# Attention pipeline step: order of the value-weighted sum and the next pair's projections, with their PSUM bank assignments

A Trainium2 kernel in raw Bass, reviewed for correctness before it was run.

## The reference

~~~python
import numpy as np
import jax
import jax.numpy as jnp
def _softmax(x, axis=-1):
    return jax.nn.softmax(x, axis=axis)
def _gelu(x):
    return jax.nn.gelu(x, approximate=True)
def _silu(x):
    return jax.nn.silu(x)
def _sigmoid(x):
    return jax.nn.sigmoid(x)
def _layernorm(x, axis=-1, eps=1e-05):
    m = jnp.mean(x, axis=axis, keepdims=True)
    v = jnp.var(x, axis=axis, keepdims=True)
    return (x - m) / jnp.sqrt(v + eps)
def _scatter_add(tgt, idx, src, axis=0):
    return tgt.at[idx].add(src)
def _segment_sum(src, seg, n):
    return jax.ops.segment_sum(src, seg, n)
kernel_name = 'mk_prb_d1_jaxref_r4_65ac6d'
def setup_inputs(seed: int=0):
    np.random.seed(seed)
    _w = jnp.asarray
    def _L0_attn_setup():
        import jax, jax.numpy as jnp
        import numpy as np
        HEADS = 8
        DIM_HEAD = 64
        SCALE = DIM_HEAD ** (-0.5)
        key = jax.random.key(seed)
        k1, k2, k3 = jax.random.split(key, 3)
        B, N, D = (2, 512, 256)
        dim_inner = HEADS * DIM_HEAD
        x = jax.random.normal(k1, (B, N, D), dtype=jnp.float32)
        W_qkv = jax.random.normal(k2, (6 * dim_inner, D), dtype=jnp.float32) * 0.02
        W_out = jax.random.normal(k3, (D, dim_inner), dtype=jnp.float32) * 0.02
        return {'x': x, 'W_qkv': W_qkv, 'W_out': W_out}
    _L0_attn_in = _L0_attn_setup()
    def _L0_ffn_setup():
        import jax, jax.numpy as jnp
        import numpy as np
        DIM = 256
        HIDDEN = 768
        SCALE = 1.0 / 127.0
        def _dequant(w_int, dtype):
            return w_int.astype(dtype) * jnp.asarray(SCALE, dtype)
        key = jax.random.key(seed)
        k_x, k_g, k_u, k_d = jax.random.split(key, 4)
        x = jax.random.normal(k_x, (4, 512, DIM), dtype=jnp.float32)
        w_gate = jax.random.randint(k_g, (HIDDEN, DIM), -127, 128, dtype=jnp.int32)
        w_up = jax.random.randint(k_u, (HIDDEN, DIM), -127, 128, dtype=jnp.int32)
        w_down = jax.random.randint(k_d, (DIM, HIDDEN), -127, 128, dtype=jnp.int32)
        return {'x': x, 'w_gate': w_gate, 'w_up': w_up, 'w_down': w_down}
    _L0_ffn_in = _L0_ffn_setup()
    _d = {'L0_attn_x': _L0_attn_in['x'], 'L0_attn_W_qkv': _L0_attn_in['W_qkv'], 'L0_attn_W_out': _L0_attn_in['W_out'], 'L0_ffn_w_gate': _L0_ffn_in['w_gate'], 'L0_ffn_w_up': _L0_ffn_in['w_up'], 'L0_ffn_w_down': _L0_ffn_in['w_down']}
    _x0 = _d['L0_attn_x']
    _d['L0_attn_x'] = jax.random.normal(jax.random.fold_in(jax.random.key(seed), 1), (8, 512, 256), dtype=_x0.dtype)
    del _x0
    return _d
def reference(L0_attn_x, L0_attn_W_qkv, L0_attn_W_out, L0_ffn_w_gate, L0_ffn_w_up, L0_ffn_w_down):
    def _L0_attn_ref(x, W_qkv, W_out):
        import jax, jax.numpy as jnp
        import numpy as np
        HEADS = 8
        DIM_HEAD = 64
        SCALE = DIM_HEAD ** (-0.5)
        B, N, D = x.shape
        h, d = (HEADS, DIM_HEAD)
        qkvs = x @ W_qkv.T
        qkvs = qkvs.reshape(B, N, 6, h, d)
        qkvs = jnp.transpose(qkvs, (2, 0, 3, 1, 4))
        qu, ku, vu, qc, kc, vc = qkvs
        qu_s = qu * SCALE
        qc_s = qc * SCALE
        neg = -jnp.finfo(x.dtype).max
        causal_mask = jnp.triu(jnp.ones((N, N), dtype=bool), 1)
        term1 = jnp.einsum('bhid,bhjd->bhij', qc_s, vu)
        term1 = jnp.where(causal_mask, 0.0, term1)
        lookahead = jax.nn.sigmoid(jnp.einsum('bhid,bhjd->bhij', qu_s, ku))
        lookahead = jnp.where(causal_mask, lookahead, 0.0)
        Su = jnp.einsum('bhij,bhkj->bhik', term1, lookahead)
        Sc = jnp.einsum('bhid,bhjd->bhij', qc_s, kc)
        scores = Sc - jax.nn.silu(Su)
        scores = jnp.where(causal_mask, neg, scores)
        attn = jax.nn.softmax(scores, axis=-1)
        out = jnp.einsum('bhij,bhjd->bhid', attn, vc)
        out = jnp.transpose(out, (0, 2, 1, 3)).reshape(B, N, h * d)
        return out @ W_out.T
    def _L0_ffn_ref(x, w_gate, w_up, w_down):
        import jax, jax.numpy as jnp
        import numpy as np
        DIM = 256
        HIDDEN = 768
        SCALE = 1.0 / 127.0
        def _dequant(w_int, dtype):
            return w_int.astype(dtype) * jnp.asarray(SCALE, dtype)
        wg = _dequant(w_gate, x.dtype)
        wu = _dequant(w_up, x.dtype)
        wd = _dequant(w_down, x.dtype)
        gate = jnp.einsum('bsd,hd->bsh', x, wg)
        up = jnp.einsum('bsd,hd->bsh', x, wu)
        h = jax.nn.silu(gate) * up
        return jnp.einsum('bsh,dh->bsd', h, wd)
    x = L0_attn_x
    xn = _layernorm(x, axis=-1)
    x = x + _L0_attn_ref(xn, L0_attn_W_qkv, L0_attn_W_out) + _L0_ffn_ref(xn, L0_ffn_w_gate, L0_ffn_w_up, L0_ffn_w_down)
    return x
_drawn_inputs = setup_inputs
def setup_inputs(seed=0):
    import zlib
    import numpy as np
    out = dict(_drawn_inputs(seed))
    spreads = {}
    factors = {'L0_attn_W_qkv': 58.509, 'L0_attn_W_out': 57.19}
    for name, (base, spread) in spreads.items():
        noise = np.random.default_rng([zlib.crc32(name.encode()), seed]).standard_normal(out[name].shape)
        drawn = base * np.exp(spread * noise) if base else spread * noise
        out[name] = jnp.asarray(drawn.astype(out[name].dtype))
    for name, factor in factors.items():
        out[name] = (out[name] * factor).astype(out[name].dtype)
    return out
~~~

## The kernel before

This version passed the check below.

Parts that the change does not touch are left out, as marked.

~~~python
import numpy as np
import concourse.bass as bass
from concourse import mybir
from contextlib import ExitStack
F32 = mybir.dt.float32
F32R = mybir.dt.float32r
I32 = mybir.dt.int32
ALU = mybir.AluOpType
ACT = mybir.ActivationFunctionType
P = 128
BATCH, SEQ, DIM = 8, 512, 256
HEADS, DH = 8, 64
INNER = HEADS * DH
HIDDEN = 768
KD = DIM // P
TT = SEQ // P
HT = HIDDEN // P
OT = INNER // P
PAIRS = HEADS // 2
EPS = 1e-5
QU, KU, VU, QC, KC, VC = range(6)
W_ORDER = (QU, KU, VU, VC, QC, KC)
TRI = 1280
GROUP = [(0, 512), (512, 512), (1024, 256)]
WIDE = {4: 0, 3: 512, 1: 896, 2: 1024}
ROWS = [(4,), (3, 1), (2,)]
HIGH, LOW = 0, 1
PRODUCTS = [(HIGH, HIGH), (HIGH, LOW), (LOW, HIGH)]
LOOK_SCALE = 1.0 / 16
SU_SCALE = 1.0 / 32
KC_FACTOR = -4.0
MASKED = 2.0 ** 100
INT_SCALE = 1.0 / 127.0
HIDDEN_SCALE = 0.5 * INT_SCALE ** 3
NO_SCORE = 3.0e38
class Shared:
    def __init__(self, nc, ctx):
        def sb(name, shape, dt):
            return ctx.enter_context(nc.sbuf_tensor(name, shape, dt))
# ... lines 40 to 48 left out
        self.o_stored = [ctx.enter_context(nc.semaphore(f"o_stored{i}")) for i in range(2)]
# ... lines 50 to 56 left out
class LayerNorm:
    def __init__(self, nc, ctx, tag, sh, first, ticks):
        self.sh, self.first, self.ticks = sh, first, ticks
        self.loaded, self.stats_done, self.agg_done, self.var_done, self.rstd_done, self.done = (
            ctx.enter_context(nc.semaphore(f"{tag}_{name}"))
# ... lines 62 to 91 left out
def prologue(nc, x, W_qkv, sh):
    ctx = ExitStack()
    with ctx:
        def sem(name):
            return ctx.enter_context(nc.semaphore(name))
        raw = ctx.enter_context(nc.sbuf_tensor("w_raw", [P, KD, 6 * INNER], F32))
        x_banks = [ctx.enter_context(nc.psum_tensor(f"x_bank{i}", [P, 512], F32)) for i in range(KD)]
        loaded = [sem(f"w_loaded{i}") for i in range(6)]
        zeroed = sem("w_zeroed")
        ident_ready = sem("w_ident_ready")
        high_done = sem("w_high_done")
        x_turned = sem("w_x_turned")
        x_high_done = sem("w_x_high_done")
        ticks = sem("w_ticks")
        norm = LayerNorm(nc, ctx, "w", sh, 0, ticks)
        block = ctx.enter_context(nc.Block())
        @block.sync
        def _(sp):
            norm.load(sp, x, 0)
            for t in W_ORDER:
                sp.dma_start(raw[:, :, t * INNER:(t + 1) * INNER],
                             W_qkv[:, t * INNER:(t + 1) * INNER].rearrange("(k p) c -> p k c", p=P)) \
                  .then_inc(loaded[t], 16)
        @block.gpsimd
        def _(pool):
            pool.memset(sh.ident[:, :], 0.0).then_inc(zeroed, 1)
            pool.memset(sh.minus_half[:, :], -0.5).then_inc(zeroed, 1)
            pool.wait_ge(zeroed, 2)
            pool.affine_select(out=sh.ident[:, :], in_=sh.ident[:, :], compare_op=ALU.not_equal, fill=1.0,
                               base=0, pattern=[[-1, P]], channel_multiplier=1).then_inc(ident_ready, 1)
            norm.take_rstd(pool, 0)
        @block.tensor
        def _(pe):
            pe.wait_ge(ident_ready, 1)
            pe.wait_ge(norm.done, 1)
            for c in range(KD):
                for i in range(TT):
                    last = pe.transpose(x_banks[c][:, i * P:(i + 1) * P],
                                        sh.xb[:, i, c * P:(c + 1) * P], sh.ident[:, :])
                last.then_inc(x_turned, 1)
        @block.scalar
        def _(act):
            for n, t in enumerate(W_ORDER):
                if n == 2:
                    for c in range(KD):
                        act.wait_ge(x_turned, c + 1)
                        act.activation(sh.xT[:, HIGH, c, :], x_banks[c][:, :], ACT.Copy).then_inc(x_high_done, 1)
                cols = slice(t * INNER, (t + 1) * INNER)
                act.wait_ge(loaded[t], 16)
                act.activation(sh.W[:, HIGH, :, cols], raw[:, :, cols], ACT.Copy,
                               scale=KC_FACTOR if t == KC else 1.0).then_inc(high_done, 1)
        @block.vector
        def _(dve):
            norm.take_stats(dve, 0)
            norm.scale(dve, 0)
            for n, t in enumerate(W_ORDER):
                if n == 2:
                    for c in range(KD):
                        dve.wait_ge(x_high_done, c + 1)
                        dve.tensor_tensor(sh.xT[:, LOW, c, :], x_banks[c][:, :], sh.xT[:, HIGH, c, :].bitcast(F32),
                                          ALU.subtract)
                cols = slice(t * INNER, (t + 1) * INNER)
                dve.wait_ge(high_done, n + 1)
                dve.scalar_tensor_tensor(sh.W[:, LOW, :, cols], raw[:, :, cols], KC_FACTOR if t == KC else 1.0,
                                         sh.W[:, HIGH, :, cols].bitcast(F32), ALU.mult, ALU.subtract)
FIRST, MIDDLE, LAST = range(3)
BANKS = 8
STEPS = PAIRS
LAST_G = BATCH * PAIRS - 1
PROJ_ORDER = [QU, KU, VU, QC, KC]
TURNS = [("L", 0, (0, 1)), ("L", 1, (2, 3)), ("L", 2, (4, 5)), ("T", 0, (6, 7)), ("T", 1, (0, 1)), ("T", 2, (2, 3)),
         ("O", 0, (4, 5)), ("proj", QU, (6,)), ("proj", KU, (7,)), ("proj", VU, (0,)), ("V", 0, (1,)),
         ("Sc", 0, (2, 3)), ("Sc", 1, (4, 5)), ("Sc", 2, (6, 7)), ("proj", QC, (0,)), ("proj", KC, (1,)),
         ("XT", 0, (2, 3)), ("Su", 0, (4, 5)), ("Su", 1, (6, 7)), ("PT", 0, (0, 1)), ("PT", 1, (2,)),
         ("PT", 2, (4, 5)), ("Su", 2, (6, 7))]
BANKS_OF = {(kind, n): banks for kind, n, banks in TURNS}
LAG = {"O": 2, "Sc": 1, "PT": 1, "proj": -1, "V": 0, "XT": 0}
def there(kind, step):
    g = step - LAG.get(kind, 0)
    if kind in ("proj", "V"):
        return step < LAST_G
    if kind == "XT":
        return step % STEPS == 2
    return 0 <= g <= LAST_G and (step <= LAST_G or kind in ("O", "Sc", "PT"))
def bank_history():
    held, before = {}, {}
    for kind, n in [("proj", QU), ("proj", KU), ("proj", VU), ("V", 0), ("proj", QC), ("proj", KC)]:
        held[BANKS_OF[kind, n][0]] = (kind, n, -1)
    for step in range(LAST_G + 3):
        for kind, n, banks in TURNS:
            if there(kind, step):
                old = [held[b] for b in banks if b in held]
                before[kind, n, step] = sorted(set((k, m, step - at) for k, m, at in old), key=str)
                held.update({b: (kind, n, step) for b in banks})
    for step in range(2 * STEPS, LAST_G - STEPS + 1):
        for kind, n, _ in TURNS:
            assert before.get((kind, n, step)) == before.get((kind, n, STEPS + step % STEPS)), (kind, n, step)
    return before
BEFORE = bank_history()
def attention(nc, x, w_gate, w_up, w_down, W_out, sh, heads_out):
    ctx = ExitStack()
    with ctx:
        def sb(name, shape, dt):
            return ctx.enter_context(nc.sbuf_tensor(name, shape, dt))
        def sem(name):
            return ctx.enter_context(nc.semaphore(name))
        ident, xb, xT = sh.ident, sh.xb, sh.xT
        qu_s = sb("qu_s", [P, 2, SEQ], F32R)
        ku_s = sb("ku_s", [P, 2, SEQ], F32R)
        vu_s = sb("vu_s", [P, 2, SEQ], F32R)
        qc_s = sb("qc_s", [P, 2, 2, SEQ], F32R)
        kc_s = sb("kc_s", [P, 2, 2, SEQ], F32R)
        v_s = sb("v_s", [P, 2, TT, 4, 2, DH], F32R)
        L_s = sb("L_s", [P, 2, 2, TRI], F32R)
        T_s = sb("T_s", [P, 2, 2, TRI], F32R)
        gate = sb("gate", [P, 2, TRI], F32)
        prob = sb("prob", [P, 2, TRI], F32)
        tanh_l = prob
        PT_s = sb("PT_s", [P, 2, 2, TRI], F32R)
        least = sb("least", [P, 2, 4], F32)
        total = sb("total", [P, 2, 4], F32)
        inv = sb("inv", [P, 2, 4], F32)
        o_low = sb("o_low", [DH, 2, SEQ], F32)
        o_s = sb("o_s", [P, 2, SEQ], F32)
        size = KD * HIDDEN
        int_gate = sb("int_gate", [P, size], I32)
        int_up = sb("int_up", [P, size], I32)
        raw_out = xb[:, :, :].rearrange("p n c -> p (n c)")
        low_max = sb("low_max", [P, 3], F32)
        low_row = sb("low_row", [1, 3 * P], F32)
        largest = sb("largest", [1, 1], F32)
        natural = [int_gate[:, :].bitcast(F32), int_up[:, :].bitcast(F32), int_gate[:, :].bitcast(F32), raw_out]
        placed = [v[:, :, :, :].rearrange("p a k c -> p a (k c)") for v in (sh.gate_w, sh.up_w, sh.down_w, sh.out_w)]
        double = [ctx.enter_context(nc.psum_tensor(f"X{i}", [P, 2, 512], F32)) for i in range(BANKS // 2)]
        L_filled = sem("L_filled")
        T_filled = sem("T_filled")
        o_filled = sem("o_filled")
        proj_filled = sem("proj_filled")
        v_filled = sem("v_filled")
        scores_filled = sem("scores_filled")
# ... lines 232 to 279 left out
        def emptied(kind, n, g, b):
# ... lines 281 to 284 left out
            if kind == "O":
                return o_copied, (g - 2) * 2 + 2
            if kind == "proj":
                return proj_low, proj_count(g + 1, n)
            if kind == "V":
# ... lines 290 to 308 left out
        def _(sp):
# ... lines 310 to 312 left out
            def store_o(g, par):
                sp.wait_ge(o_copied, 2 * g + 2)
                sp.sem_inc(ticks, 1)
                sp.dma_start(heads_out[bass.ds(g * P, P), :], o_s[:, par, :]).then_inc(o_stored[par], 16)
            def step(part, b, q, g, back1, back2, ahead):
                if q == 0:
                    if part != FIRST:
# ... lines 320 to 325 left out
                if part == LAST and q == 3:
# ... lines 327 to 329 left out
                    load_weight(2, int_gate[:, :], w_down)
                if back2:
                    store_o(g - 2, q % 2)
            batches(sp, lambda b, part: run_steps(b, part, step))
# ... lines 334 to 340 left out
        def _(pool):
# ... lines 342 to 360 left out
            def norm(g, j):
# ... lines 362 to 366 left out
                last.then_inc(prob_ready, 1)
            def step(part, b, q, g, back1, back2, ahead):
                mask_tanh(g, 0)
                mask_tanh(g, 1)
# ... lines 371 to 386 left out
        def _(pe):
# ... lines 388 to 413 left out
            def project(part, b, q, g, t):
                project_into(take_bank(part, b, g, "proj", t)[:, :], t, (q + 1) % PAIRS)
            def values_into(out, half, two):
                cols = slice(VC * INNER + half * 2 * P, VC * INNER + (half + 1) * 2 * P)
# ... lines 418 to 426 left out
            def look_ahead(part, b, g, j):
                if j == 0:
                    pe.wait_ge(proj_low, proj_count(g, KU))
                both = take_bank(part, b, g, "L", j)
                for w in ROWS[j]:
# ... lines 432 to 446 left out
                            rows = slice(h * DH, (h + 1) * DH)
                            last = pe.matmul(both[:, h, at:at + w * P], vu_s[rows, a, J * P:(J + 1) * P],
                                             qc_s[rows, q % 2, c, J * P:SEQ], start=(n == 0), stop=(n == 2))
                last.then_inc(T_filled, 1)
            def scores(part, b, q, g, j):
                if j == 0:
                    pe.wait_ge(proj_low, proj_count(g - 1, KC))
                par = (q - 1) % 2
                both = take_bank(part, b, g, "Sc", j)
                for w in ROWS[j]:
                    I, at = w - 1, WIDE[w] - GROUP[j][0]
                    for n, (a, c) in enumerate(PRODUCTS):
                        for h in range(2):
                            rows = slice(h * DH, (h + 1) * DH)
                            last = pe.matmul(both[:, h, at:at + w * P], qc_s[rows, par, a, I * P:(I + 1) * P],
                                             kc_s[rows, par, c, 0:w * P], start=(n == 0), stop=(n == 2))
                last.then_inc(scores_filled, 1)
            def sum_up(part, b, g, j):
                if j == 0:
                    pe.wait_ge(T_ready, after(g, 2))
                    pe.wait_ge(L_ready, after(g, 2))
                both = take_bank(part, b, g, "Su", j)
                for h in range(2):
                    for w in ROWS[j]:
                        I, at = w - 1, WIDE[w] - GROUP[j][0]
                        for J in range(I, -1, -1):
                            to = WIDE[TT - J] + (I - J) * P
                            for n, (a, c) in enumerate(PRODUCTS):
                                last = pe.matmul(both[:, h, at:at + (J + 1) * P], T_s[:, h, a, to:to + P],
                                                 L_s[:, h, c, WIDE[J + 1]:WIDE[J + 1] + (J + 1) * P],
                                                 start=(J == I and n == 0), stop=(J == 0 and n == 2))
                last.then_inc(Su_filled, 1)
            def turn_row(out, h, w):
                K = TT - w
                for I in range(K, TT):
                    last = pe.transpose(out[:, (I - K) * P:(I - K + 1) * P],
                                        prob[:, h, WIDE[I + 1] + K * P:WIDE[I + 1] + (K + 1) * P], ident[:, :])
                return last
            def turn_probs(part, b, g):
                pe.wait_ge(prob_ready, after(g - 1, 2))
                for n, h in ((0, 0), (1, None), (2, 1)):
                    tile = take_bank(part, b, g, "PT", n)
                    if n == 1:
                        turn_row(tile[:, 0:256], 0, 2)
                        last = turn_row(tile[:, 256:512], 1, 2)
                    else:
                        turn_row(tile[:, 0, 0:512], h, 4)
                        turn_row(tile[:, 1, 0:384], h, 3)
                        last = turn_row(tile[:, 1, 384:512], h, 1)
                    last.then_inc(PT_filled, 1)
            def attend(part, b, q, g):
                both = take_bank(part, b, g, "O", 0)
                for h in range(2):
                    slot = (2 * (q - 2) + h) % HEADS
                    pe.wait_ge(PT_low, after(g - 2, 1 + h))
                    for K in range(TT):
                        at = WIDE[TT - K]
                        for c in (HIGH, LOW):
                            last = pe.matmul(both[:, h, K * P:SEQ], v_s[:, slot // 4, K, slot % 4, :, :],
                                             PT_s[:, h, c, at:at + (TT - K) * P],
                                             start=(K == 0 and c == HIGH), stop=(K == TT - 1 and c == LOW))
                    last.then_inc(o_filled, 1)
            def step(part, b, q, g, back1, back2, ahead):
                now["q"] = q
                for j in range(3):
                    look_ahead(part, b, g, j)
                for j in range(3):
                    term1(part, b, q, g, j)
                if back2:
                    attend(part, b, q, g)
                if ahead:
                    if q == 3:
                        pe.wait_ge(xT_low, (b + 1) * KD)
                    project(part, b, q, g, QU)
                    project(part, b, q, g, KU)
                    project(part, b, q, g, VU)
                    values_into(take_bank(part, b, g, "V", 0), (q + 1) // 2 % 2, (q + 1) % 2)
                if back1:
                    for j in range(3):
                        scores(part, b, q, g, j)
                if ahead:
                    project(part, b, q, g, QC)
                    project(part, b, q, g, KC)
                if q == 2:
                    transpose_x(part, b, g)
                sum_up(part, b, g, 0)
                sum_up(part, b, g, 1)
                if back1:
                    turn_probs(part, b, g)
                sum_up(part, b, g, 2)
            for t in PROJ_ORDER:
                if t == QC:
                    pe.wait_ge(proj_low, proj_count(0, VU))
                if t == KC:
                    pe.wait_ge(v_low, 1)
                project_into(bank("proj", t)[:, :], t, 0)
                if t == VU:
                    values_into(bank("V", 0), 0, 0)
            batches(pe, lambda b, part: run_steps(b, part, step))
            attend(LAST, BATCH, 0, LAST_G + 1)
            for j in range(3):
                scores(LAST, BATCH, 0, LAST_G + 1, j)
            turn_probs(LAST, BATCH, LAST_G + 1)
            attend(LAST, BATCH, 1, LAST_G + 2)
        @block.scalar
        def _(act):
            def high_xT(part, b):
                for k in range(KD):
                    act.wait_ge(xT_filled, b * KD + k + 1)
                    act.activation(xT[:, HIGH, k, :], bank("XT", 0)[:, k, :], ACT.Copy).then_inc(xT_high, 1)
            def high_proj(g, t, par):
                dst = {KU: ku_s[:, HIGH, :], VU: vu_s[:, HIGH, :], KC: kc_s[:, par, HIGH, :],
                       QU: qu_s[:, HIGH, :], QC: qc_s[:, par, HIGH, :]}[t]
                act.wait_ge(proj_filled, proj_count(g, t))
                act.activation(dst, bank("proj", t)[:, :], ACT.Copy).then_inc(proj_high, 1)
            def high_values(n, half, two):
                act.wait_ge(v_filled, n)
                act.activation(v_s[:, half, 2 * two:2 * two + 2, :, HIGH, :],
                               bank("V", 0).rearrange("p (n h c) -> p n h c", n=2, h=4), ACT.Copy).then_inc(v_high, 1)
            def tanh_of_L(g, j):
                c, n = GROUP[j]
                act.wait_ge(L_filled, after(g, j))
                if j == 0 and not (isinstance(g, int) and g < 2):
                    act.wait_ge(PT_filled, after(g - 2, 2))
                act.activation(tanh_l[:, :, c:c + n], bank("L", j)[:, :, 0:n], ACT.Tanh, scale=LOOK_SCALE) \
                   .then_inc(tanh_done, 1)
            def high_T(g, j):
                c, n = GROUP[j]
                act.wait_ge(T_filled, after(g, j))
                if j == 0 and not (isinstance(g, int) and g == 0):
                    act.wait_ge(Su_filled, after(g - 1, 2))
                act.activation(T_s[:, :, HIGH, c:c + n], bank("T", j)[:, :, 0:n], ACT.Copy).then_inc(T_high, 1)
            def high_L(g, j):
                c, n = GROUP[j]
                act.wait_ge(tanh_masked, after(g, j))
                act.activation(L_s[:, :, HIGH, c:c + n], tanh_l[:, :, c:c + n], ACT.Copy, bias=1.0).then_inc(L_high, 1)
            def gate_of(g, j):
                c, n = GROUP[j]
                if not (isinstance(g, int) and g == 0):
                    act.wait_ge(scores_emptied, after(g - 1, j))
                act.wait_ge(Su_filled, after(g, j))
                act.activation(gate[:, :, c:c + n], bank("Su", j)[:, :, 0:n], ACT.Tanh, scale=SU_SCALE) \
                   .then_inc(gate_done, 1)
            def exp_of(g, j):
                act.wait_ge(scores_emptied, after(g, j))
                for h in range(2):
                    for w in ROWS[j]:
                        v = prob[:, h, WIDE[w]:WIDE[w] + w * P]
                        last = act.activation(v, v, ACT.Exp, bias=least[:, h, w - 1:w], scale=-1.0,
                                              accum_out=total[:, h, w - 1:w])
                last.then_inc(exp_done, 1)
            def high_PT(g, n):
                act.wait_ge(PT_filled, after(g, n))
                if n == 1:
                    src = bank("PT", 1).rearrange("p (h c) -> p h c", h=2)
                    act.activation(PT_s[:, :, HIGH, 1024:TRI], src, ACT.Copy).then_inc(PT_high, 1)
                else:
                    src = bank("PT", n)[:, :, :].rearrange("p n c -> p (n c)")
                    act.activation(PT_s[:, n // 2, HIGH, 0:1024], src, ACT.Copy).then_inc(PT_high, 1)
            def copy_o_low(g):
                act.wait_ge(o_filled, 2 * g + 2)
                if not (isinstance(g, int) and g == 0):
                    act.wait_ge(o_copied, 2 * g)
                act.activation(o_low[:, :, :], bank("O", 0)[DH:P, :, :], ACT.Copy).then_inc(o_low_copied, 1)
            def high_weights(n):
                act.wait_ge(made_float, n + 1)
                act.activation(placed[n][:, HIGH, :], natural[n], ACT.Copy).then_inc(w_high, 1)
            def step(part, b, q, g, back1, back2, ahead):
                par = (q + 1) % 2
                for j in range(3):
                    tanh_of_L(g, j)
                if back1:
                    gate_of(g - 1, 2)
                for j in range(3):
                    high_T(g, j)
                for j in range(3):
                    high_L(g, j)
                if back2:
                    copy_o_low(g - 2)
                if ahead:
                    high_proj(g + 1, QU, par)
                    high_proj(g + 1, KU, par)
                    high_proj(g + 1, VU, par)
                    high_values(g + 2, (q + 1) // 2 % 2, (q + 1) % 2)
                if back1:
                    exp_of(g - 1, 0)
                if ahead:
                    high_proj(g + 1, QC, par)
                if back1:
                    exp_of(g - 1, 1)
                if ahead:
                    high_proj(g + 1, KC, par)
                if q == 2:
                    high_xT(part, b)
                if back1:
                    exp_of(g - 1, 2)
                gate_of(g, 0)
                gate_of(g, 1)
                if back1:
                    for n in range(3):
                        high_PT(g - 1, n)
                if part == LAST and q == 3:
                    high_weights(0)
                    high_weights(1)
            for t in PROJ_ORDER:
                high_proj(0, t, 0)
                if t == VU:
                    high_values(1, 0, 0)
            batches(act, lambda b, part: run_steps(b, part, step))
            gate_of(LAST_G, 2)
            copy_o_low(LAST_G - 1)
            for j in range(3):
                exp_of(LAST_G, j)
            high_weights(2)
            for n in range(3):
                high_PT(LAST_G, n)
            act.wait_ge(w_loaded[3], 16)
            act.activation(placed[3][:, HIGH, :], natural[3], ACT.Copy).then_inc(w_high, 1)
            copy_o_low(LAST_G)
        @block.vector
        def _(dve):
            def low_xT(b):
                for k in range(KD):
                    dve.wait_ge(xT_high, b * KD + k + 1)
                    dve.tensor_tensor(xT[:, LOW, k, :], bank("XT", 0)[:, k, :], xT[:, HIGH, k, :].bitcast(F32),
                                      ALU.subtract).then_inc(xT_low, 1)
            def low_proj(g, t, par):
                tile = {KU: ku_s[:, :, :], VU: vu_s[:, :, :], KC: kc_s[:, par, :, :], QU: qu_s[:, :, :],
                        QC: qc_s[:, par, :, :]}[t]
                dve.wait_ge(proj_high, proj_count(g, t))
                dve.tensor_tensor(tile[:, LOW, :], bank("proj", t)[:, :], tile[:, HIGH, :].bitcast(F32),
                                  ALU.subtract).then_inc(proj_low, 1)
            def low_values(n, half, two):
                dve.wait_ge(v_high, n)
                dve.tensor_tensor(v_s[:, half, 2 * two:2 * two + 2, :, LOW, :],
                                  bank("V", 0).rearrange("p (n h c) -> p n h c", n=2, h=4),
                                  v_s[:, half, 2 * two:2 * two + 2, :, HIGH, :].bitcast(F32), ALU.subtract) \
                   .then_inc(v_low, 1)
            def make_float(n):
                dve.wait_ge(w_loaded[n], 16)
                ints = (int_gate, int_up, int_gate)[n]
                dve.tensor_copy(natural[n], ints[:, :]).then_inc(made_float, 1)
            def low_weights(n):
                dve.wait_ge(w_high, n + 1)
                dve.tensor_tensor(placed[n][:, LOW, :], natural[n], placed[n][:, HIGH, :].bitcast(F32),
                                  ALU.subtract).then_inc(w_low, 1)
            def take_low_max(n):
                dve.wait_ge(w_low, n + 1)
                dve.tensor_reduce(low_max[:, n:n + 1], placed[n][:, LOW, :].bitcast(F32), mybir.AxisListType.X, ALU.max,
                                  apply_absolute_value=True).then_inc(low_max_taken, 1)
            def take_has_low():
                dve.wait_ge(low_max_gathered, 16)
                dve.tensor_reduce(largest[:, :], low_row[:, :], mybir.AxisListType.X, ALU.max).then_inc(largest_taken, 1)
# ... lines 700 to 705 left out
                                         L_s[:, :, HIGH, c:c + n].bitcast(F32), ALU.add, ALU.subtract) \
                   .then_inc(L_ready, 1)
            def low_T(g, j):
                c, n = GROUP[j]
                dve.wait_ge(T_high, after(g, j))
                dve.tensor_tensor(T_s[:, :, LOW, c:c + n], bank("T", j)[:, :, 0:n],
                                  T_s[:, :, HIGH, c:c + n].bitcast(F32), ALU.subtract).then_inc(T_low, 1)
            def silu_of(g, j):
                c, n = GROUP[j]
                dve.wait_ge(gate_done, after(g, j))
                dve.scalar_tensor_tensor(gate[:, :, c:c + n], gate[:, :, c:c + n], 1.0, bank("Su", j)[:, :, 0:n],
                                         ALU.add, ALU.mult).then_inc(silu_done, 1)
            def minus_scores(g, j):
                wait_before(dve, scores_filled, after(g, j))
                wait_before(dve, silu_masked, after(g, j))
                if j == 0:
                    wait_before(dve, L_ready, after(g + 1, 2)) if not (isinstance(g, int) and g == LAST_G) else None
                for h in range(2):
                    for w in ROWS[j]:
                        at = WIDE[w] - GROUP[j][0]
                        last = dve.tensor_tensor_reduce(prob[:, h, WIDE[w]:WIDE[w] + w * P],
                                                        bank("Sc", j)[:, h, at:at + w * P],
                                                        gate[:, h, WIDE[w]:WIDE[w] + w * P], SU_SCALE, NO_SCORE,
                                                        ALU.add, ALU.min, least[:, h, w - 1:w])
                last.then_inc(scores_emptied, 1)
            def inverse(g, j):
                for h in range(2):
                    for i, w in enumerate(ROWS[j]):
                        if h == 0 and i == 0:
                            dve.wait_ge(exp_done, after(g, j))
                        last = dve.reciprocal(inv[:, h, w - 1:w], total[:, h, w - 1:w])
                last.then_inc(inv_done, 1)
            def low_PT(g, n):
                dve.wait_ge(PT_high, after(g, n))
                if n == 1:
                    src, part = bank("PT", 1).rearrange("p (h c) -> p h c", h=2), PT_s[:, :, :, 1024:TRI]
                    out, high = part[:, :, LOW, :], part[:, :, HIGH, :]
                else:
                    src = bank("PT", n)[:, :, :].rearrange("p n c -> p (n c)")
                    out, high = PT_s[:, n // 2, LOW, 0:1024], PT_s[:, n // 2, HIGH, 0:1024]
                dve.tensor_tensor(out, src, high.bitcast(F32), ALU.subtract).then_inc(PT_low, 1)
            def sum_o(g, par):
                if not (isinstance(g, int) and g < 2):
                    dve.wait_ge(o_stored[par], (g // 2) * 16 if isinstance(g, int) else stored_before(g))
                dve.wait_ge(o_low_copied, g + 1)
                for h in range(2):
                    rows = slice(h * DH, (h + 1) * DH)
                    dve.tensor_tensor(o_s[rows, par, :], bank("O", 0)[0:DH, h, :], o_low[:, h, :], ALU.add) \
                       .then_inc(o_copied, 1)
            def stored_before(g):
                return now["stored"]
            now = {}
            def norm(g, j):
                wait_before(dve, inv_done, after(g, j))
                for h in range(2):
                    for w in ROWS[j]:
                        v = prob[:, h, WIDE[w]:WIDE[w] + w * P]
                        last = dve.tensor_scalar(v, v, inv[:, h, w - 1:w], None, ALU.mult)
                last.then_inc(prob_ready, 1)
            def step(part, b, q, g, back1, back2, ahead):
                par = (q + 1) % 2
                now["stored"] = (b * 2 + (q - 2 - (q % 2)) // 2) * 16
                if back1:
                    silu_of(g - 1, 2)
                for j in range(3):
                    low_T(g, j)
                for j in range(3):
                    low_L(g, j)
                if back2:
                    sum_o(g - 2, q % 2)
                if ahead:
                    low_proj(g + 1, QU, par)
                    low_proj(g + 1, KU, par)
                    low_proj(g + 1, VU, par)
                    low_values(g + 2, (q + 1) // 2 % 2, (q + 1) % 2)
                if back1:
                    minus_scores(g - 1, 0)
                    minus_scores(g - 1, 1)
                    inverse(g - 1, 0)
                    minus_scores(g - 1, 2)
                if ahead:
                    low_proj(g + 1, QC, par)
                if back1:
                    inverse(g - 1, 1)
                if ahead:
                    low_proj(g + 1, KC, par)
                if q == 2:
                    low_xT(b)
                if back1:
                    inverse(g - 1, 2)
                if q == 0:
                    ln.take_stats(dve, b + 1)
                if q == 1:
                    ln.scale(dve, b + 1)
                silu_of(g, 0)
                silu_of(g, 1)
                if part == LAST and q == 3:
                    low_weights(0)
                if back1:
                    for n in range(3):
                        low_PT(g - 1, n)
                if part == LAST:
                    if q == 2:
                        make_float(0)
                        make_float(1)
                    if q == 3:
                        low_weights(1)
                        take_low_max(0)
                        take_low_max(1)
            for t in PROJ_ORDER:
                low_proj(0, t, 0)
                if t == VU:
                    low_values(1, 0, 0)
            batches(dve, lambda b, part: run_steps(b, part, step))
            silu_of(LAST_G, 2)
            make_float(2)
            sum_o(LAST_G - 1, 0)
            minus_scores(LAST_G, 0)
            minus_scores(LAST_G, 1)
            inverse(LAST_G, 0)
            norm(LAST_G, 0)
            minus_scores(LAST_G, 2)
            inverse(LAST_G, 1)
            norm(LAST_G, 1)
            inverse(LAST_G, 2)
            norm(LAST_G, 2)
            low_weights(2)
            for n in range(3):
                low_PT(LAST_G, n)
            take_low_max(2)
            low_weights(3)
            sum_o(LAST_G, 1)
            take_has_low()
def ffn_and_sum(nc, x, sh, heads_out, out):
    ctx = ExitStack()
    with ctx:
        def sb(name, shape, dt):
            return ctx.enter_context(nc.sbuf_tensor(name, shape, dt))
        def sem(name):
            return ctx.enter_context(nc.semaphore(name))
        xb, xT = sh.xb, sh.xT
        xres = sb("f_xres", [P, TT, DIM], F32)
        act_s = sb("f_act", [P, 2, SEQ], F32)
        h_s = sb("f_h", [P, 2, HT, SEQ], F32R)
# ... lines 850 to 852 left out
        def pb(name):
            return ctx.enter_context(nc.psum_tensor(name, [P, 512], F32))
        G = [pb(f"f_G{i}") for i in range(2)]
        U = [pb(f"f_U{i}") for i in range(2)]
        Y = [pb(f"f_Y{i}") for i in range(2)]
        XT = [pb(f"f_XT{i}") for i in range(2)]
# ... lines 859 to 1099 left out
def build(nc, x, W_qkv, W_out, w_gate, w_up, w_down, out):
    x_rows = x.rearrange("b n d -> (b n) d")
    out_rows = out.rearrange("b n d -> (b n) d")
    heads_out = nc.dram_tensor("heads_out", [BATCH * INNER, SEQ], F32).ap()
# ... lines 1104 to 1108 left out
_INS = ["L0_attn_x", "L0_attn_W_qkv", "L0_attn_W_out", "L0_ffn_w_gate", "L0_ffn_w_up", "L0_ffn_w_down"]
def kernel(**inputs):
# ... lines 1111 to 1114 left out
    for name in _INS:
# ... lines 1116 to 1118 left out
        args.append(nc.dram_tensor(f"in_{name}", a.shape, mybir.dt.from_np(a.dtype), kind="ExternalInput").ap())
    out = nc.dram_tensor("out", (BATCH, SEQ, DIM), F32, kind="ExternalOutput").ap()
# ... lines 1121 to 1124 left out
~~~

## The change

Each pipeline step ran the attend product of pair g-2 before the QU, KU, VU and V projections of pair g+1. The change puts the projections first on PE, ACT and DVE, so that they start as soon as the L and T banks drain, and the attend product follows them. Banks are dealt out again to match: the four projections take 4 to 7 and O takes (0, 1). `bank_history` recomputes from `TURNS` which earlier tenant each bank must wait for.

~~~diff
--- before.py
+++ after.py
@@ -159,9 +159,9 @@
 STEPS = PAIRS
 LAST_G = BATCH * PAIRS - 1
 PROJ_ORDER = [QU, KU, VU, QC, KC]
 TURNS = [("L", 0, (0, 1)), ("L", 1, (2, 3)), ("L", 2, (4, 5)), ("T", 0, (6, 7)), ("T", 1, (0, 1)), ("T", 2, (2, 3)),
-         ("O", 0, (4, 5)), ("proj", QU, (6,)), ("proj", KU, (7,)), ("proj", VU, (0,)), ("V", 0, (1,)),
+         ("proj", QU, (4,)), ("proj", KU, (5,)), ("proj", VU, (6,)), ("V", 0, (7,)), ("O", 0, (0, 1)),
          ("Sc", 0, (2, 3)), ("Sc", 1, (4, 5)), ("Sc", 2, (6, 7)), ("proj", QC, (0,)), ("proj", KC, (1,)),
          ("XT", 0, (2, 3)), ("Su", 0, (4, 5)), ("Su", 1, (6, 7)), ("PT", 0, (0, 1)), ("PT", 1, (2,)),
          ("PT", 2, (4, 5)), ("Su", 2, (6, 7))]
 BANKS_OF = {(kind, n): banks for kind, n, banks in TURNS}
@@ -511,17 +511,17 @@
                 for j in range(3):
                     look_ahead(part, b, g, j)
                 for j in range(3):
                     term1(part, b, q, g, j)
-                if back2:
-                    attend(part, b, q, g)
                 if ahead:
                     if q == 3:
                         pe.wait_ge(xT_low, (b + 1) * KD)
                     project(part, b, q, g, QU)
                     project(part, b, q, g, KU)
                     project(part, b, q, g, VU)
                     values_into(take_bank(part, b, g, "V", 0), (q + 1) // 2 % 2, (q + 1) % 2)
+                if back2:
+                    attend(part, b, q, g)
                 if back1:
                     for j in range(3):
                         scores(part, b, q, g, j)
                 if ahead:
@@ -620,15 +620,15 @@
                 for j in range(3):
                     high_T(g, j)
                 for j in range(3):
                     high_L(g, j)
-                if back2:
-                    copy_o_low(g - 2)
                 if ahead:
                     high_proj(g + 1, QU, par)
                     high_proj(g + 1, KU, par)
                     high_proj(g + 1, VU, par)
                     high_values(g + 2, (q + 1) // 2 % 2, (q + 1) % 2)
+                if back2:
+                    copy_o_low(g - 2)
                 if back1:
                     exp_of(g - 1, 0)
                 if ahead:
                     high_proj(g + 1, QC, par)
@@ -770,15 +770,15 @@
                 for j in range(3):
                     low_T(g, j)
                 for j in range(3):
                     low_L(g, j)
-                if back2:
-                    sum_o(g - 2, q % 2)
                 if ahead:
                     low_proj(g + 1, QU, par)
                     low_proj(g + 1, KU, par)
                     low_proj(g + 1, VU, par)
                     low_values(g + 2, (q + 1) // 2 % 2, (q + 1) % 2)
+                if back2:
+                    sum_o(g - 2, q % 2)
                 if back1:
                     minus_scores(g - 1, 0)
                     minus_scores(g - 1, 1)
                     inverse(g - 1, 0)
~~~

## The check

The check is the build for the chip, then a run in the instruction-level simulator with its race detector on. The run must end, and the outputs must be finite and agree with the reference within bounds. The ways it can end:

A. it passes
B. a data race: two accesses to the same memory (SBUF, PSUM or DRAM) that nothing orders, a PSUM bank conflict among them
C. a semaphore race: a wait that different increments can meet, or an increment or clear that is not ordered with a wait and can change what the wait sees
D. deadlock or hang: instructions wait on each other for ever, whether the build finds the cycle, the simulator stops, or the run times out
E. NaN or inf turns up in an output or on the way
F. wrong values: finite, but they differ from the reference by more than the check allows
G. a read of memory that was never written or still holds another tile's data, or an access out of bounds
H. the build refuses the kernel: no space, an operand or instruction that the hardware rules do not allow, or a check of the builder such as low-precision accumulation
I. the chip stops the program with an error

## The review, before the run

**Order against the table.** PE now issues L0-2, T0-2, QU, KU, VU, V, attend, Sc0-2, QC, KC, XT, Su0, Su1, PT0-2, Su2. This is the new `TURNS` line for line. The tail (attend, scores, `turn_probs`, attend) also agrees with steps 32 and 33 of `there`.

**Bank tenants, steady state.**
- QU(4) and KU(5) follow L2. VU(6) and V(7) follow T0.
- O(0,1) follows T1, and Sc0 follows T2.
- Sc1(4,5) follows QU and KU. Sc2(6,7) follows VU and V.
- QC(0) and KC(1) follow O, and PT0 follows QC and KC. The rest is unchanged.

Every kind here already appeared as a predecessor in the old table, so `emptied` must already answer for it. O gives `o_copied, (g - 2) * 2 + 2`. `sum_o` adds two per pair, and it runs only after ACT's `o_low_copied`, so both readers are finished.

**Edges.**
- Step 0: L0 follows QC and KC, L2 follows QU and KU, and T0 follows VU and V, all of step -1. QC and KC follow T1, Su0 follows QU and KU, Su1 follows VU and V.
- Step 1: there is no O yet, so QC and KC again follow T1.
- Step 31: there are no projections, so Sc1 follows L2, Sc2 follows T0 and PT0 follows O (count 60).
- Step 32: O follows PT0 of step 31, Sc1 follows PT2 of step 31, and PT0 follows O (count 62, met by `sum_o(LAST_G - 1, 0)`).
- Step 33: O follows PT0 of step 32.

The periodicity assert compares steps 8..27 with 4..7. O has been present since step 2 and XT depends only on q, so it holds.

**Prologue projections.** The waits on `proj_count(0, VU)` and `v_low` 1 were needed when QC and KC reused VU's and V's banks. The six banks are now distinct, so these waits are redundant and still satisfiable.

**v_s.** Step g writes pair g+1, the slots of pair g-3. ACT waited for that pair's `o_filled` in `copy_o_low(g - 3)` one step earlier. Attend now runs after the V write of its own step, but it reads pair g-2: at q=2 it reads slots 0,1 while slots 6,7 are written. Attend has no `v_low` wait of its own. KC's bank used to supply one; Sc2 now does in step g-3, Su1 does at step 0, and T0 and the prologue do for the first pair.

**qu_s, ku_s, vu_s.** These are single buffers, and the PE projections now follow term1 directly. ACT overwrites them only after `high_T(g, 2)` has waited on `T_filled`, so all L and T reads are complete. DVE follows through `proj_high`.

**PT_s, o_low, o_s.** `high_PT(g - 1)` still comes after `copy_o_low(g - 2)` in ACT's order, so attend's reads have ended. `o_low` is guarded by `o_copied` and `o_s` by `o_stored[par]`; neither count changed.

**Deadlock.** ACT and DVE received the same swap as PE. QU needs tanh of L2, VU needs `low_T(g, 0)`, O needs `low_T(g, 1)`, and Sc1 and Sc2 need the four low parts. QC needs `sum_o`, which DVE runs before `minus_scores`. `sum_o` needs only attend, ACT's copy and an older store. At q=3 the `xT_low` wait is met by step q=2. Every wait points backwards in `TURNS` order, so no cycle forms.

**PSUM flags and numerics.** The Trainium skill's PSUM page says a first matmul clears the written bits of its whole bank, on the quadrants that the matmul writes. Attend's first matmul covers 512 columns in each of banks 0 and 1, and each projection owns one bank. Operands and summation order are unchanged, so the values are too.

**Least trusted place.** The unseen bodies of `take_bank` and `emptied` deserve the least trust. They must use the true step in the first and last batch. The old table already needed this: its Sc1 followed L2 at step 1, and its PT0 followed T1 at step 31. The middle loop has one more register-valued wait on PE in each step, a small build risk.

A 92%, B 3%, C 1%, D 2%, E 0.3%, F 0.7%, G 0.3%, H 0.5%, I 0.2%.

Forecast: A.

## The result

The version failed with a data race.

~~~text
RaceCondition: Single-core race (core 0)
WRITE(v_s) without proper synchronization with prior op READ(v_s) which is PE instruction #692, but this WRITE is only synchronized with PE instructions through #690.
Prior Instruction I-1766 :  PE Matmult out=[dt.float32@X0_set:[[1024, 128], [1, 512]]] in=[dt.float32r@PT_s_set+1280:[[5120, 128], [1, 512]], dt.float32r@v_s_set+256:[[4096, 128], [1, 128]]] start_tensor_calc=False stop_tensor_calc=False tile_size=(128, 128) tile_position=(0, 0) 
Current Instruction I-4278 : ACT Activation wait:S[v_filled]>=5 out=[dt.float32r@v_s_set:[[4096, 128], [128, 8], [1, 64]]] in=[dt.float32@X3_set+512:[[1024, 128], [1, 512]], 0, 1, 0] func=ActivationFunctionType.Copy  update:S[v_high]++1
~~~

## The repair

A later version passed the same check. Against the failing version:

~~~diff
--- before.py
+++ after.py
@@ -154,19 +154,19 @@
                 dve.wait_ge(high_done, n + 1)
                 dve.scalar_tensor_tensor(sh.W[:, LOW, :, cols], raw[:, :, cols], KC_FACTOR if t == KC else 1.0,
                                          sh.W[:, HIGH, :, cols].bitcast(F32), ALU.mult, ALU.subtract)
 FIRST, MIDDLE, LAST = range(3)
 BANKS = 8
 STEPS = PAIRS
 LAST_G = BATCH * PAIRS - 1
 PROJ_ORDER = [QU, KU, VU, QC, KC]
 TURNS = [("L", 0, (0, 1)), ("L", 1, (2, 3)), ("L", 2, (4, 5)), ("T", 0, (6, 7)), ("T", 1, (0, 1)), ("T", 2, (2, 3)),
-         ("proj", QU, (4,)), ("proj", KU, (5,)), ("proj", VU, (6,)), ("V", 0, (7,)), ("O", 0, (0, 1)),
+         ("proj", QU, (4,)), ("proj", KU, (5,)), ("O", 0, (6, 7)), ("proj", VU, (0,)), ("V", 0, (1,)),
          ("Sc", 0, (2, 3)), ("Sc", 1, (4, 5)), ("Sc", 2, (6, 7)), ("proj", QC, (0,)), ("proj", KC, (1,)),
          ("XT", 0, (2, 3)), ("Su", 0, (4, 5)), ("Su", 1, (6, 7)), ("PT", 0, (0, 1)), ("PT", 1, (2,)),
          ("PT", 2, (4, 5)), ("Su", 2, (6, 7))]
 BANKS_OF = {(kind, n): banks for kind, n, banks in TURNS}
 LAG = {"O": 2, "Sc": 1, "PT": 1, "proj": -1, "V": 0, "XT": 0}
 def there(kind, step):
     g = step - LAG.get(kind, 0)
     if kind in ("proj", "V"):
         return step < LAST_G
@@ -511,22 +511,23 @@
                 for j in range(3):
                     look_ahead(part, b, g, j)
                 for j in range(3):
                     term1(part, b, q, g, j)
                 if ahead:
                     if q == 3:
                         pe.wait_ge(xT_low, (b + 1) * KD)
                     project(part, b, q, g, QU)
                     project(part, b, q, g, KU)
+                if back2:
+                    attend(part, b, q, g)
+                if ahead:
                     project(part, b, q, g, VU)
                     values_into(take_bank(part, b, g, "V", 0), (q + 1) // 2 % 2, (q + 1) % 2)
-                if back2:
-                    attend(part, b, q, g)
                 if back1:
                     for j in range(3):
                         scores(part, b, q, g, j)
                 if ahead:
                     project(part, b, q, g, QC)
                     project(part, b, q, g, KC)
                 if q == 2:
                     transpose_x(part, b, g)
                 sum_up(part, b, g, 0)
@@ -618,22 +619,23 @@
                 if back1:
                     gate_of(g - 1, 2)
                 for j in range(3):
                     high_T(g, j)
                 for j in range(3):
                     high_L(g, j)
                 if ahead:
                     high_proj(g + 1, QU, par)
                     high_proj(g + 1, KU, par)
+                if back2:
+                    copy_o_low(g - 2)
+                if ahead:
                     high_proj(g + 1, VU, par)
                     high_values(g + 2, (q + 1) // 2 % 2, (q + 1) % 2)
-                if back2:
-                    copy_o_low(g - 2)
                 if back1:
                     exp_of(g - 1, 0)
                 if ahead:
                     high_proj(g + 1, QC, par)
                 if back1:
                     exp_of(g - 1, 1)
                 if ahead:
                     high_proj(g + 1, KC, par)
                 if q == 2:
@@ -768,22 +770,23 @@
                 if back1:
                     silu_of(g - 1, 2)
                 for j in range(3):
                     low_T(g, j)
                 for j in range(3):
                     low_L(g, j)
                 if ahead:
                     low_proj(g + 1, QU, par)
                     low_proj(g + 1, KU, par)
+                if back2:
+                    sum_o(g - 2, q % 2)
+                if ahead:
                     low_proj(g + 1, VU, par)
                     low_values(g + 2, (q + 1) // 2 % 2, (q + 1) % 2)
-                if back2:
-                    sum_o(g - 2, q % 2)
                 if back1:
                     minus_scores(g - 1, 0)
                     minus_scores(g - 1, 1)
                     inverse(g - 1, 0)
                     minus_scores(g - 1, 2)
                 if ahead:
                     low_proj(g + 1, QC, par)
                 if back1:
                     inverse(g - 1, 1)
~~~

## Which parts matter

Each of these was run through the same check:

- only the part of the repair at lines 163 to 163 (from `("proj", QU, (4,)), ("proj", KU, (5,)), ("proj", VU, (6,)), ("V", 0, (`) of the failing version: failed with a data race, as before
- only the part of the repair at lines 520 to 523 (from `project(part, b, q, g, VU)`) of the failing version: passed the check
- only the part of the repair at lines 627 to 630 (from `high_proj(g + 1, VU, par)`) of the failing version: passed the check
- only the part of the repair at lines 777 to 780 (from `low_proj(g + 1, VU, par)`) of the failing version: failed with a data race, as before

## Why

**What V writes.** `high_values` writes `v_s[:, half, 2 * two:2 * two + 2, :, HIGH, :]`: two token tiles of all four slots of one half. It is not the write of one pair. `v_s` is `[P, 2, TT, 4, 2, DH]`, so a half is 2048 elements, a token tile 512 and a slot 128. The reported write, `v_s_set:[[4096, 128], [128, 8], [1, 64]]`, is two tiles times four slots from offset 0: half 0, tiles 0 and 1.

The calls pass `(q + 1) // 2 % 2, (q + 1) % 2`, and `attend` reads slot `(2 * (q - 2) + h) % HEADS` over every `K`. Per trip:

- q=0: writes half 0, tiles 2,3; attend reads slots 4,5, half 1.
- q=1: writes half 1, tiles 0,1; attend reads slots 6,7, half 1. They collide.
- q=2: writes half 1, tiles 2,3; attend reads slots 0,1, half 0.
- q=3: writes half 0, tiles 0,1; attend reads slots 2,3, half 0. They collide.

So at odd q the step overwrites token tiles 0 and 1 of the half that the same step's attend reads.

**The message.** `S[v_filled]>=5` is n = g + 2, so g = 3, which is q=3 of the first batch. The destination then holds the next batch's values. The reader's offset `v_s_set+256` is half 0, K=0, slot 2. `PT_s_set+1280` is h=0, LOW. This is attend of pair 1 in that same step. Step 1 also has q=1, but no attend runs there, so g = 3 is the first collision.

**What ordered them before.** The passing version had two orders, each enough by itself.

1. PE ran `attend` before `values_into`. Matmuls complete in program order, so `v_filled` rose only after the reads.
2. ACT ran `copy_o_low(g - 2)`, which waits on `o_filled` at 2(g-2)+2, before `high_values`.

The change swapped both engines and so removed both. ACT's write itself now waits only for `v_filled`, which matmuls ahead of attend in PE's order raise, and no earlier wait on ACT covers that attend. The `copy_o_low(g - 3)` of the step before covers pair 0, not pair 1. Synchronisation "through #690" fits the end of the V group. The omitted bodies keep the exact numbering out of reach.

**The repair.** The runs of the parts decide.

- PE part alone (`attend` moved ahead of `project(part, b, q, g, VU)`): passes. It restores order 1, since V's increment again follows the reads.
- ACT part alone (`copy_o_low(g - 2)` moved ahead of the VU and V copies): passes. It restores order 2.
- `TURNS` alone: the race stays. The new bank assignment does not make ACT's V copy wait for that step's attend.
- DVE part alone: the race stays. `sum_o` does not hold back ACT's write.

Either sufficient part is a real cure, because the write then waits for something that happens after the reads. `low_values` follows through `v_high`. The `TURNS` and DVE edits do not cure this race when each is made alone, and either cure passes without them. They keep the bank table and DVE's order in line with the new PE order, O now sitting between KU and VU.

**Not settled.** The tool reports the matmul's read as prior to ACT's write. Whether the remaining attend matmuls of that step (K=1, and h=1) would then have read the next batch's values is not shown. The collision at q=1 was not reached by the failing run, which stopped at the first race. It follows from the index arithmetic only.

## On a chip

Yes, it could do harm: the architecture page of the Trainium skill says the engines run in parallel and are ordered only by semaphores, and here none holds ACT's write until attend has read. If ACT writes before some of attend's matmuls read, those matmuls would multiply the older batch's probabilities by values that are partly or wholly the next batch's V in token tiles 0 and 1, which would give finite but wrong output. This rests on that page and the code; no chip run is shown.

## The review in hindsight

The review forecast A and gave B 3%. It looked at the right buffer, but the step that went wrong is "Step g writes pair g+1, the slots of pair g-3." This treats V as if it were written one pair per step, like the Q/K projections; the index says otherwise. From it came "ACT waited for that pair's `o_filled` in `copy_o_low(g - 3)` one step earlier", which closed the suspicion falsely.

The example, "at q=2 it reads slots 0,1 while slots 6,7 are written", is wrong about the write. At q=2 the write covers all four slots of half 1, tiles 2 and 3. It also samples a harmless trip; working q=3 or q=1 from the write's own index would have shown the overlap.

The printed lines were enough: the destination `v_s[:, half, 2 * two:2 * two + 2, :, HIGH, :]`, the arguments `(q + 1) // 2 % 2, (q + 1) % 2`, and attend's `slot // 4, K, slot % 4`. The review noted that "Attend now runs after the V write of its own step" but did not ask what had ordered the old pair of operations. The same misreading makes "Sc2 now does in step g-3" incomplete for pairs 0 and 2, whose last V write is in step g-2.

The bank tenants and the deadlock analysis met no contradiction in the runs.

## What to carry to other kernels

When a change swaps two operations on several engines at once, list every buffer the two share, not only the PSUM banks being dealt out again. For each, find what used to order the reader before the overwriter: here PE program order, carried to ACT by the `v_filled` wait, and an earlier ACT wait on `o_filled` each did so, and swapping both engines removed both. Take the footprint of each write from its index expression and work out every residue of the trip number, since a buffer filled by halves can collide on some trips and not on others. A bank-history table does not check SBUF buffers, though its waits may be what happens to order some of them, so look again at those when banks are dealt out anew.
